# A change to a kernel

A Trainium2 kernel in raw Bass for eight cores. Each change is traced through the code before it is run; then its result is given, and at the end why.

## The inputs

From the reference program:

~~~python
kernel_name = 'mk_prb_d1_jaxref_2048_5848e3'
def setup_inputs(seed: int = 0):
    np.random.seed(seed)
    _w = jnp.asarray
    def _L0_attn_setup():
        import jax, jax.numpy as jnp
        import numpy as np
        HIDDEN = 2048
        NUM_HEADS = 16
        HEAD_DIM = HIDDEN // NUM_HEADS
        SCALE = HEAD_DIM ** (-0.5)
        key = jax.random.key(seed)
        ks = jax.random.split(key, 5)
        B, S = (2, 2048)
        init = HIDDEN ** (-0.5)
        return {'hidden_states': jax.random.normal(ks[0], (B, S, HIDDEN), dtype=jnp.float32), 'Wq': jax.random.normal(ks[1], (HIDDEN, HIDDEN), dtype=jnp.float32) * init, 'Wk': jax.random.normal(ks[2], (HIDDEN, HIDDEN), dtype=jnp.float32) * init, 'Wv': jax.random.normal(ks[3], (HIDDEN, HIDDEN), dtype=jnp.float32) * init, 'Wo': jax.random.normal(ks[4], (HIDDEN, HIDDEN), dtype=jnp.float32) * init}
    _L0_attn_in = _L0_attn_setup()
    def _L0_ffn_setup():
        import jax, jax.numpy as jnp
        import numpy as np
        B_, S, D = (4, 4096, 2048)
        OUT = 2048
        E, R = (8, 16)
        ALPHA = 32.0
        SCALING = ALPHA / R
        key = jax.random.key(seed)
        ks = jax.random.split(key, 6)
        x = jax.random.normal(ks[0], (B_, S, D), dtype=jnp.float32)
        W_base = jax.random.normal(ks[1], (OUT, D), dtype=jnp.float32) * D ** (-0.5)
        b_base = jax.random.normal(ks[2], (OUT,), dtype=jnp.float32) * 0.01
        router_W = jax.random.normal(ks[3], (E, D), dtype=jnp.float32) * D ** (-0.5)
        A = jax.random.normal(ks[4], (E, R, D), dtype=jnp.float32) * D ** (-0.5)
        Bw = jax.random.normal(ks[5], (E, OUT, R), dtype=jnp.float32) * 0.02
        return {'x': x, 'W_base': W_base, 'b_base': b_base, 'router_W': router_W, 'A': A, 'Bw': Bw}
    _L0_ffn_in = _L0_ffn_setup()
    _d = {
        "L0_attn_hidden_states": _L0_attn_in["hidden_states"],
        "L0_attn_Wq": _L0_attn_in["Wq"],
        "L0_attn_Wk": _L0_attn_in["Wk"],
        "L0_attn_Wv": _L0_attn_in["Wv"],
        "L0_attn_Wo": _L0_attn_in["Wo"],
        "L0_ffn_W_base": _L0_ffn_in["W_base"],
        "L0_ffn_b_base": _L0_ffn_in["b_base"],
        "L0_ffn_router_W": _L0_ffn_in["router_W"],
        "L0_ffn_A": _L0_ffn_in["A"],
        "L0_ffn_Bw": _L0_ffn_in["Bw"],
    }
    _x0 = _d["L0_attn_hidden_states"]
    _d["L0_attn_hidden_states"] = jax.random.normal(jax.random.fold_in(jax.random.key(seed), 1), (4, 2048, 2048), dtype=_x0.dtype)
    del _x0
    return _d
~~~

## The kernel

This version passes the check below. Parts that the changes do not touch are left out, as marked.

~~~python
import numpy as np
import ml_dtypes
import concourse.bass as bass
import concourse.mybir as mybir
from contextlib import ExitStack
from concourse.bass_utils import run_bass_kernel_spmd
F32 = mybir.dt.float32
BF16 = mybir.dt.bfloat16
AF = mybir.ActivationFunctionType
ALU = mybir.AluOpType
AX = mybir.AxisListType
D = 2048
S = 2048
SO = 1024
H = 16
E = 8
R = 16
NC_ = 16
TW = 256
NX = S // TW
XT = NC_ * TW
NT = S // 128
ER = E * R
AW = ER + E
WC = NC_ * 128
SCALE = 128.0 ** -0.5
SHIFT = -24.0
EPS = 1e-5
LAG = 3
NP = 5
PRO = (("V", 0), ("V", 1), ("V", 2), ("V", 3), ("K", 0), ("Q", 0), ("V", 4), ("V", 5), ("V", 6), ("V", 7), ("K", 1),
       ("Q", 1), ("V", 8), ("V", 9), ("V", 10), ("V", 11), ("K", 2), ("V", 12), ("V", 13), ("V", 14), ("K", 3),
       ("V", 15))
def pro_evicted(m):
    n = sum(kind == "V" for kind, _ in PRO[:m + 1])
    return n, m + 1 - n
def slot_units(h):
    if h < 15:
        units = [("K", s, 16) for s in range(4)] + [("Q", s, 16) for s in range(2)]
        if h < 12:
            units += [("V", 4 * (h % 4) + i, 16) for i in range(4)]
        return units
    return [("A", t, 4) for t in range(8)] + [("B", 0, 16), ("T", 0, 2), ("B", 1, 16)]
def ticks_after(h, t):
    total = sum(u[2] for u in slot_units(h))
    steps = 15 if 12 <= h < 15 else 16
    return min(total, -(-total * (t + 1) // steps))
def units_ending(h, t):
    out, at = [], 0
    before = ticks_after(h, t - 1) if t > 0 else 0
    for i, u in enumerate(slot_units(h)):
        at += u[2]
        if before < at <= ticks_after(h, t):
            out.append(i)
    return out
UNITS_BEFORE = [sum(10 if k < 12 else 6 for k in range(h)) for h in range(16)]
def turn(h, t):
    return 16 * h + t + max(h - 1, 0) + (1 if h >= 1 and t >= 2 else 0)
def sum_turn(h):
    return 16 * (h + 1) + 2 + h if h < 15 else turn(15, 15) + 1
def build():
    nc = bass.Bass("TRN2", target_bir_lowering=False)
    x_d = nc.dram_tensor("x", [NX, 128, NC_, TW], F32, kind="ExternalInput").ap()
    wq_d = nc.dram_tensor("wq", [H, 128, WC], F32, kind="ExternalInput").ap()
    wk_d = nc.dram_tensor("wk", [H, 128, WC], F32, kind="ExternalInput").ap()
    wv_d = nc.dram_tensor("wv", [4, 4, 128, WC], F32, kind="ExternalInput").ap()
    wo_d = nc.dram_tensor("wo", [NC_, 128, WC], F32, kind="ExternalInput").ap()
    wb_d = nc.dram_tensor("wb", [NC_, 128, WC], F32, kind="ExternalInput").ap()
    aw_d = nc.dram_tensor("aw", [128, NC_ * AW], F32, kind="ExternalInput").ap()
    bw_d = nc.dram_tensor("bw", [ER, D], F32, kind="ExternalInput").ap()
    bb_d = nc.dram_tensor("bb", [128, NC_], F32, kind="ExternalInput").ap()
    eye_d = nc.dram_tensor("eye", [128, 128], BF16, kind="ExternalInput").ap()
    y_d = nc.dram_tensor("y", [D, SO], F32, kind="ExternalOutput").ap()
    with ExitStack() as top:
        EC = top.enter_context
        def sb(name, shape, dt):
            return EC(nc.sbuf_tensor(name, shape, dt))
        xn_s = sb("xn_s", [128, NX * XT], BF16)
        attn_s = sb("attn_s", [128, H * SO], BF16)
        v_s = sb("v_s", [128, 2 * NT * 512], BF16)
        w_s = sb("w_s", [128, 8 * WC], BF16)
        k_s = sb("k_s", [128, 2 * S], BF16)
        q_s = sb("q_s", [128, 2 * SO], BF16)
        p_s = sb("p_s", [128, NP * SO], BF16)
        sum_s = sb("sum_s", [128, 2 * SO], BF16)
        rec_s = sb("rec_s", [128, SO], F32)
        aw_s = sb("aw_s", [128, NC_ * AW], BF16)
        bw_s = sb("bw_s", [ER, D], BF16)
        hm_s = sb("hm_s", [128, SO], BF16)
        ht_s = sb("ht_s", [128, SO], BF16)
        eye_s = sb("eye_s", [128, 128], BF16)
        mean_s = sb("mean_s", [128, 128], BF16)
        ones_s = sb("ones_s", [128, 128], BF16)
        comb_s = sb("comb_s", [128, 128], F32)
        r_s = sb("r_s", [128, NT], F32)
        warm_s = sb("warm_s", [128, 1], F32)
        bb_s = sb("bb_s", [128, NC_], F32)
        mx_s = sb("mx_s", [128, 8], F32)
        mk_s = sb("mk_s", [128, 8 * E], F32)
        c_s = sb("c_s", [128, 3], F32)
        sq_s = attn_s[:, 0:2 * XT]
        scr = attn_s[:, 2 * XT:2 * XT + 16 * TW]
        mp_s = scr[:, 0:2 * TW].bitcast(F32)
        sp_s = scr[:, 2 * TW:4 * TW].bitcast(F32)
        ln_s = scr[:, 4 * TW:6 * TW].bitcast(F32)
        mb_s = scr[:, 6 * TW:8 * TW]
        rb_s = scr[:, 8 * TW:16 * TW]
        stg_s = v_s[:, 0:NT * 512].bitcast(F32)
        P0 = EC(nc.psum_tensor("P0", [128, 1024], F32))
        P1 = EC(nc.psum_tensor("P1", [128, 1024], F32))
        PAV = EC(nc.psum_tensor("PAV", [128, 1024], F32))
        PPJ = EC(nc.psum_tensor("PPJ", [128, 1024], F32))
        PS = (P0, P1)
        def bank(b):
            return (P0, P1, PAV, PPJ)[b // 2][:, (b % 2) * 512:(b % 2 + 1) * 512]
        def sem(name):
            return EC(nc.semaphore(name))
        d_x = [sem(f"d_x{i}") for i in range(2 * NX)]
        d_wv = [sem(f"d_wv{i}") for i in range(4)]
        d_wk = [sem(f"d_wk{i}") for i in range(2)]
        d_wq = [sem(f"d_wq{i}") for i in range(2)]
        d_wo = [sem(f"d_wo{i}") for i in range(8)]
        d_xr = [sem(f"d_xr{i}") for i in range(4)]
        d_y = [sem(f"d_y{i}") for i in range(4)]
        d_aw, d_bw, d_bb, d_eye = (sem(n) for n in ("d_aw", "d_bw", "d_bb", "d_eye"))
        s_const, s_mp, s_mean, s_cen, s_sp, s_r, s_kq, s_xn, s_ev, s_rt, s_coll, s_norm, s_y = (
            sem(n) for n in ("s_const", "s_mp", "s_mean", "s_cen", "s_sp", "s_r", "s_kq", "s_xn", "s_ev", "s_rt",
                             "s_coll", "s_norm", "s_y"))
        a_warm, a_sq, a_ln, a_rstd, a_ev, a_turn, a_rec = (
            sem(n) for n in ("a_warm", "a_sq", "a_ln", "a_rstd", "a_ev", "a_turn", "a_rec"))
        t_m1, t_m2, t_s1, t_s2, t_r, t_pro, t_unit, t_sc, t_av, t_sum, t_base, t_y = (
            sem(n) for n in ("t_m1", "t_m2", "t_s1", "t_s2", "t_r", "t_pro", "t_unit", "t_sc", "t_av", "t_sum",
                             "t_base", "t_y"))
        xn4 = xn_s[:].rearrange("p (t c k) -> p t c k", c=NC_, k=TW)
        def xslice(c, s):
            return xn4[:, 2 * s:2 * s + 2, c, :]
        def xtok(c, t):
            o = (t // 2) * XT + c * TW + (t % 2) * 128
            return xn_s[:, o:o + 128]
        def two(ap):
            return ap.rearrange("p (a b) -> p a b", b=TW)
        def wslot(i):
            return w_s[:, i * WC:(i + 1) * WC]
        def wk(h, c):
            return wslot(4 + 2 * (h % 2))[:, c * 128:(c + 1) * 128]
        def wq(h, c):
            return wslot(5 + 2 * (h % 2))[:, c * 128:(c + 1) * 128]
        def wv(c):
            return w_s[:, c * 512:(c + 1) * 512]
        def kbuf(h):
            return k_s[:, (h % 2) * S:(h % 2 + 1) * S]
        def qbuf(h):
            return q_s[:, (h % 2) * SO:(h % 2 + 1) * SO]
        def vbuf(g, t):
            o = ((g % 2) * NT + t) * 512
            return v_s[:, o:o + 512]
        def pbuf(i):
            return p_s[:, (i % NP) * SO:(i % NP + 1) * SO]
        def sumbuf(h):
            return sum_s[:, (h % 2) * SO:(h % 2 + 1) * SO]
        def ybank(u):
            return bank(((7, 6), (0, 1), (2, 3), (4, 5))[u // 2 % 4][u % 2])
        def xres(u):
            return stg_s[:, (u % 4) * 512:(u % 4 + 1) * 512]
        def yout(u):
            return stg_s[:, (4 + u % 4) * 512:(5 + u % 4) * 512]
        block = EC(nc.Block())
        @block.sync
        def _(e):
            e.dma_start(out=eye_s[:], in_=eye_d).then_inc(d_eye, 16)
            e.dma_start(out=bb_s[:], in_=bb_d).then_inc(d_bb, 16)
            for u in range(32):
                j, s = u // 2, u % 2
                if u == 0:
                    e.wait_ge(t_av, 16 * 12)
                if u >= 4:
                    e.wait_ge(s_y, u - 3)
                e.dma_start(out=two(xres(u)), in_=x_d[2 * s:2 * s + 2, :, j, :].rearrange("t p k -> p t k")
                            ).then_inc(d_xr[u % 4], 16)
        @block.gpsimd
        def _(e):
            def load_x(i):
                for half in range(2):
                    o = i * XT + half * (XT // 2)
                    e.dma_start(out=xn_s[:, o:o + XT // 2].rearrange("p (c k) -> p c k", k=TW),
                                in_=x_d[i, :, half * 8:half * 8 + 8, :]).then_inc(d_x[2 * i + half], 16)
            def load_wv(g):
                for part in range(4):
                    e.dma_start(out=wslot(part), in_=wv_d[g, part]).then_inc(d_wv[part], 16)
            def load_wkq(h):
                e.dma_start(out=wslot(4 + 2 * (h % 2)), in_=wk_d[h]).then_inc(d_wk[h % 2], 16)
                e.dma_start(out=wslot(5 + 2 * (h % 2)), in_=wq_d[h]).then_inc(d_wq[h % 2], 16)
            def load_wo(n):
                src = (wb_d, wo_d)[n % 2][n // 2]
                e.dma_start(out=wslot(n % 8), in_=src).then_inc(d_wo[n % 8], 16)
            load_x(0)
            load_x(1)
            load_wv(0)
            load_wkq(0)
            for i in range(2, NX):
                load_x(i)
            load_wkq(1)
            e.dma_start(out=bw_s[:], in_=bw_d).then_inc(d_bw, 16)
            e.dma_start(out=aw_s[:], in_=aw_d).then_inc(d_aw, 16)
            e.wait_ge(t_pro, len(PRO))
            load_wv(1)
            for h in range(2, H):
                if h >= 3:
# ... lines 209 to 228 left out
        def _(e):
            e.memset(mean_s[:], 1.0 / D)
            e.memset(ones_s[:], 1.0)
            e.memset(comb_s[:], 1.0 / 32)
            e.memset(c_s[:, 0:1], SHIFT)
            e.memset(c_s[:, 1:2], EPS)
            e.memset(c_s[:, 2:3], 0.0).then_inc(s_const, 1)
            def xchunks(i, half):
                o = i * XT + half * (XT // 2)
                return xn_s[:, o:o + XT // 2].rearrange("p (c k) -> p c k", k=TW)
            def rows(buf, i):
                return buf[:, i * TW:(i + 1) * TW].unsqueeze(1).to_broadcast([128, NC_ // 2, TW])
            def mean_parts(i):
                e.wait_ge(t_m1, i + 1)
                if i >= 1:
                    e.wait_ge(t_m2, i)
                e.tensor_copy(mp_s, bank(0)[:, 0:TW]).then_inc(s_mp, 1)
            def centre(i):
                e.wait_ge(t_m2, i + 1)
                if i >= 2:
                    e.wait_ge(s_cen, 2 * i - 2)
                e.tensor_copy(mb_s[:, (i % 2) * TW:(i % 2 + 1) * TW], bank(1)[:, 0:TW]).then_inc(s_mean, 1)
                e.wait_ge(s_mean, i + 1)
                for half in range(2):
                    e.tensor_sub(xchunks(i, half), xchunks(i, half), rows(mb_s, i % 2)).then_inc(s_cen, 1)
            def square_parts(i):
                e.wait_ge(t_s1, i + 1)
                if i >= 1:
                    e.wait_ge(t_s2, i)
                e.tensor_copy(sp_s, bank(2)[:, 0:TW]).then_inc(s_sp, 1)
            def by_token(i):
                e.wait_ge(t_r, i + 1)
                e.tensor_copy(r_s[:, 2 * i:2 * i + 2], bank(3)[:, TW:TW + 2]).then_inc(s_r, 1)
            def evict_kq(kind, s):
                m = PRO.index((kind, s))
                e.wait_ge(t_pro, m + 1)
                e.wait_ge(a_rstd, 2 * s + 2)
                dst = kbuf(0) if kind == "K" else qbuf(0)
                e.tensor_mul(dst[:, s * 512:(s + 1) * 512], bank(4 + m % 4), rb_s[:, s * 512:(s + 1) * 512]
                             ).then_inc(s_kq, 1)
            def scale(i):
                e.wait_ge(t_pro, (6, 6, 12, 12, 17, 17, 22, 22)[i])
                e.wait_ge(a_rstd, i + 1)
                e.wait_ge(a_sq, 2 * i + 2)
                e.wait_ge(s_cen, 2 * i + 2)
                for half in range(2):
                    e.tensor_mul(xchunks(i, half), xchunks(i, half), rows(rb_s, i)).then_inc(s_xn, 1)
            mean_parts(0)
            centre(0)
            mean_parts(1)
            centre(1)
            square_parts(0)
            square_parts(1)
            by_token(0)
            by_token(1)
            mean_parts(2)
            evict_kq("K", 0)
            centre(2)
            evict_kq("Q", 0)
            mean_parts(3)
            square_parts(2)
            centre(3)
            scale(0)
            by_token(2)
            mean_parts(4)
            scale(1)
            square_parts(3)
            centre(4)
            mean_parts(5)
            by_token(3)
            evict_kq("K", 1)
            centre(5)
            square_parts(4)
            mean_parts(6)
            evict_kq("Q", 1)
            centre(6)
            scale(2)
            by_token(4)
            scale(3)
            square_parts(5)
            mean_parts(7)
            centre(7)
            by_token(5)
            square_parts(6)
            square_parts(7)
            evict_kq("K", 2)
            by_token(6)
            scale(4)
            scale(5)
            by_token(7)
            evict_kq("K", 3)
            scale(6)
            scale(7)
            def collapse(g):
                h, t = g // 16, g % 16
                e.wait_ge(a_turn, turn(h, t) + 1)
                if t == 0:
                    if h >= 2:
                        e.wait_ge(t_sum, h - 1)
                    e.tensor_copy(sumbuf(h), pbuf(g)).then_inc(s_coll, 1)
                else:
                    e.wait_ge(s_coll, g)
                    e.tensor_add(sumbuf(h), sumbuf(h), pbuf(g)).then_inc(s_coll, 1)
            def normalise(h):
                e.wait_ge(a_rec, h + 1)
                e.wait_ge(t_av, 16 * (h + 1))
                e.tensor_mul(attn_s[:, h * SO:(h + 1) * SO], PAV[:], rec_s[:]).then_inc(s_norm, 1)
            def evict(h, i):
                kind, idx, _ = slot_units(h)[i]
# ... lines 338 to 375 left out
            for u in range(31):
# ... lines 377 to 381 left out
                e.scalar_tensor_tensor(yout(u), ybank(u), bb_s[:, j:j + 1], xres(u),
                                       ALU.add, ALU.add).then_inc(s_y, 1)
            for half in range(2):
                part = slice(half * TW, (half + 1) * TW)
                e.wait_ge(t_y, 32 + half)
                if half == 0:
                    e.wait_ge(d_xr[3], 16 * 8)
                    e.wait_ge(d_y[3], 16 * 7)
                e.scalar_tensor_tensor(yout(31)[:, part], ybank(31 + half)[:, 0:TW], bb_s[:, 15:16],
                                       xres(31)[:, part], ALU.add, ALU.add).then_inc(s_y, 1)
        @block.scalar
        def _(e):
            e.wait_ge(s_const, 1)
            e.activation(warm_s[:], c_s[:, 2:3], AF.Exp, bias=c_s[:, 2:3]).then_inc(a_warm, 1)
            def square(i):
                for half in range(2):
                    e.wait_ge(s_cen, 2 * i + half + 1)
                    if i >= 2:
                        e.wait_ge(t_s1, i - 1)
                    o, q = i * XT + half * (XT // 2), (i % 2) * XT + half * (XT // 2)
                    e.activation(sq_s[:, q:q + XT // 2], xn_s[:, o:o + XT // 2], AF.Square,
                                 bias=c_s[:, 2:3]).then_inc(a_sq, 1)
            def rstd(i):
                e.wait_ge(t_s2, i + 1)
                if i >= 1:
                    e.wait_ge(a_rstd, i)
                e.activation(ln_s, bank(3)[:, 0:TW], AF.Ln, bias=c_s[:, 1:2]).then_inc(a_ln, 1)
                e.wait_ge(a_ln, i + 1)
                e.activation(rb_s[:, i * TW:(i + 1) * TW], ln_s, AF.Exp, bias=c_s[:, 2:3],
                             scale=-0.5).then_inc(a_rstd, 1)
            def evict_v(*tiles):
                for t in tiles:
                    m = PRO.index(("V", t))
                    e.wait_ge(t_pro, m + 1)
                    e.wait_ge(s_r, t // 2 + 1)
                    e.activation(vbuf(0, t), bank(4 + m % 4), AF.Copy, scale=r_s[:, t:t + 1]).then_inc(a_ev, 1)
            square(0)
            square(1)
            rstd(0)
            rstd(1)
            evict_v(0, 1, 2, 3)
            square(2)
            rstd(2)
            square(3)
            evict_v(4, 5)
            rstd(3)
            square(4)
            evict_v(6, 7)
            rstd(4)
            square(5)
            evict_v(8)
            square(6)
            rstd(5)
            evict_v(9, 10)
            square(7)
            rstd(6)
            evict_v(11)
            rstd(7)
            evict_v(12, 13, 14, 15)
            def recip(h):
                e.wait_ge(t_sum, h + 1)
                if h >= 1:
                    e.wait_ge(s_norm, h)
                e.activation(rec_s[:], PS[sum_turn(h) % 2][:], AF.Ln, bias=c_s[:, 2:3]).then_inc(a_turn, 1)
                e.wait_ge(a_turn, sum_turn(h) + 1)
                e.activation(rec_s[:], rec_s[:], AF.Exp, bias=c_s[:, 2:3], scale=-1.0).then_inc(a_rec, 1)
            for h in range(H):
                for t in range(16):
                    g = 16 * h + t
                    e.wait_ge(t_sc, g + 1)
                    if g >= NP:
                        e.wait_ge(t_av, g - NP + 1)
                        e.wait_ge(s_coll, g - NP + 1)
                    e.activation(pbuf(g), PS[turn(h, t) % 2][:], AF.Exp, bias=c_s[:, 0:1],
                                 scale=SCALE).then_inc(a_turn, 1)
                    if h >= 1 and t == 1:
                        recip(h - 1)
            recip(15)
            for u in range(31):
                j, s = u // 2, u % 2
                e.wait_ge(s_y, u + 1)
                e.dma_start(out=y_d[j * 128:(j + 1) * 128, s * 512:(s + 1) * 512], in_=yout(u)
                            ).then_inc(d_y[u % 4], 16)
            for half in range(2):
                o = SO - 2 * TW + half * TW
                e.wait_ge(s_y, 32 + half)
                e.dma_start(out=y_d[15 * 128:16 * 128, o:o + TW], in_=yout(31)[:, half * TW:(half + 1) * TW]
                            ).then_inc(d_y[3], 16)
            for i in range(4):
                e.wait_ge(d_y[i], 16 * (9 if i == 3 else 8))
        @block.tensor
        def _(e):
            e.wait_ge(s_const, 1)
            def quarter(out, c):
                return out[32 * (c % 4):32 * (c % 4) + 32, 0:TW]
            def mean_parts(i):
                if i >= 1:
                    e.wait_ge(s_mp, i)
                for c in range(NC_):
                    if c % 8 == 0:
                        e.wait_ge(d_x[2 * i + c // 8], 16)
                    last = e.matmul(quarter(bank(0), c), lhsT=mean_s[:, 0:32], rhs=xn4[:, i, c, :],
                                    start=(c < 4), stop=(c >= NC_ - 4), tile_position=(0, 32 * (c % 4)))
                last.then_inc(t_m1, 1)
            def mean(i):
                e.wait_ge(s_mp, i + 1)
                if i >= 1:
                    e.wait_ge(s_mean, i)
                e.matmul(bank(1)[:, 0:TW], lhsT=comb_s[:], rhs=mp_s, start=True, stop=True).then_inc(t_m2, 1)
            def square_parts(i):
                if i >= 1:
                    e.wait_ge(s_sp, i)
                for c in range(NC_):
                    if c % 8 == 0:
                        e.wait_ge(a_sq, 2 * i + c // 8 + 1)
                    o = (i % 2) * XT + c * TW
                    last = e.matmul(quarter(bank(2), c), lhsT=mean_s[:, 0:32], rhs=sq_s[:, o:o + TW],
                                    start=(c < 4), stop=(c >= NC_ - 4), tile_position=(0, 32 * (c % 4)))
                last.then_inc(t_s1, 1)
            def variance(i):
                e.wait_ge(s_sp, i + 1)
                if i >= 1:
                    e.wait_ge(a_ln, i)
                    e.wait_ge(s_r, i)
                e.matmul(bank(3)[:, 0:TW], lhsT=comb_s[:], rhs=sp_s, start=True, stop=True).then_inc(t_s2, 1)
            def by_token(i):
                e.wait_ge(a_rstd, i + 1)
                for k in range(2):
                    o = i * TW + k * 128
                    last = e.matmul(bank(3)[:, TW + k:TW + k + 1], lhsT=rb_s[0:1, o:o + 128], rhs=ones_s[0:1, 0:1],
                                    start=True, stop=True)
                last.then_inc(t_r, 1)
            def pro_bank(m):
                if m >= 4:
                    v, kq = pro_evicted(m - 4)
                    if PRO[m - 4][0] == "V":
                        e.wait_ge(a_ev, v)
                    else:
                        e.wait_ge(s_kq, kq)
                return bank(4 + m % 4)
            def pro_v(t):
                out = pro_bank(PRO.index(("V", t)))
                for c in range(NC_):
                    if c % 8 == 0:
                        e.wait_ge(s_cen, 2 * (t // 2) + c // 8 + 1)
                    last = e.matmul(out, lhsT=xtok(c, t), rhs=wv(c), start=(c == 0), stop=(c == NC_ - 1))
                    if c == NC_ - 1:
                        last.then_inc(t_pro, 1)
                    if c == 7:
                        yield
            def pro_kq(kind, s):
                out = pro_bank(PRO.index((kind, s)))
                e.wait_ge(s_cen, 4 * s + 4)
                w = wk if kind == "K" else wq
                for c in range(NC_):
                    last = e.matmul(two(out), lhsT=w(0, c), rhs=xslice(c, s), start=(c == 0), stop=(c == NC_ - 1))
                    if c == NC_ - 1:
                        last.then_inc(t_pro, 1)
                    if c == 7:
                        yield
            def both(unit):
                for _ in unit:
                    pass
# ... lines 545 to 571 left out
            e.wait_ge(d_wq[0], 16)
            unit = pro_kq("Q", 0)
            next(unit)
            mean(2)
            both(unit)
            unit = pro_v(4)
            next(unit)
            mean_parts(3)
            both(unit)
            square_parts(2)
            mean(3)
            unit = pro_v(5)
            next(unit)
            variance(2)
            both(unit)
            unit = pro_v(6)
            next(unit)
            by_token(2)
            mean_parts(4)
            both(unit)
            unit = pro_v(7)
            next(unit)
            square_parts(3)
            mean(4)
            both(unit)
            variance(3)
            mean_parts(5)
            both(pro_kq("K", 1))
            by_token(3)
            mean(5)
            unit = pro_kq("Q", 1)
            next(unit)
            square_parts(4)
            mean_parts(6)
            both(unit)
            variance(4)
            mean(6)
            both(pro_v(8))
            by_token(4)
            unit = pro_v(9)
            next(unit)
            square_parts(5)
            mean_parts(7)
            both(unit)
            variance(5)
            mean(7)
            both(pro_v(10))
            by_token(5)
            square_parts(6)
            unit = pro_v(11)
            next(unit)
            variance(6)
            both(unit)
            unit = pro_kq("K", 2)
            next(unit)
            square_parts(7)
            both(unit)
            unit = pro_v(12)
            next(unit)
            by_token(6)
            both(unit)
            variance(7)
            both(pro_v(13))
            by_token(7)
            both(pro_v(14))
            both(pro_kq("K", 3))
            both(pro_v(15))
            def base(j, s, out):
                n = 2 * j
                e.wait_ge(d_wo[n % 8], 16 * (n // 8 + 1))
                for c in range(NC_):
                    last = e.matmul(two(out), lhsT=wslot(n % 8)[:, c * 128:(c + 1) * 128], rhs=xslice(c, s),
                                    start=(c == 0), stop=False)
                    if c == NC_ - 1 and s == 1:
                        last.then_inc(t_base, 1)
                    yield
            def fill(h):
                for i, (kind, idx, _) in enumerate(slot_units(h)):
                    n = UNITS_BEFORE[h] + (8 if kind == "T" else i)
                    if kind == "B":
                        e.wait_ge(s_ev, UNITS_BEFORE[15] + 8 + idx)
                        yield from base(0, idx, ybank(idx))
                        continue
                    out = bank(6 + n % 2)
                    if n < 2:
                        e.wait_ge(a_ev, pro_evicted(len(PRO) - 4 + n)[0])
                    else:
                        e.wait_ge(s_ev, n - 1)
# ... lines 660 to 698 left out
                    if kind == "T":
                        e.wait_ge(d_eye, 16)
                        e.wait_ge(s_ev, UNITS_BEFORE[15] + 8)
                        for t in range(8):
                            last = e.transpose(out.bitcast(BF16)[:, t * 128:(t + 1) * 128],
                                               hm_s[:, t * 128:(t + 1) * 128], eye_s[:])
                            if t == 7:
                                last.then_inc(t_unit, 1)
                            if t % 4 == 3:
                                yield
            def scores(h, t):
                if t == 0:
                    if h == 0:
                        e.wait_ge(s_kq, 6)
                        e.wait_ge(s_mean, NX)
                    else:
                        e.wait_ge(s_ev, UNITS_BEFORE[h - 1] + 6)
                if turn(h, t) == 1:
                    e.wait_ge(s_r, NX)
                if turn(h, t) >= 2:
                    e.wait_ge(a_turn, turn(h, t) - 1)
                for s in range(2):
                    last = e.matmul(PS[turn(h, t) % 2][:, s * 512:(s + 1) * 512],
                                    lhsT=kbuf(h)[:, t * 128:(t + 1) * 128], rhs=qbuf(h)[:, s * 512:(s + 1) * 512],
                                    start=True, stop=True)
                last.then_inc(t_sc, 1)
            def weighted(g):
                h, t = g // 16, g % 16
                e.wait_ge(a_turn, turn(h, t) + 1)
                if t == 0:
                    if h == 0:
                        e.wait_ge(a_ev, NT)
                    else:
                        e.wait_ge(s_norm, h)
                        if h % 4 == 0:
# ... lines 734 to 739 left out
            def row_sums(h):
                e.wait_ge(s_coll, 16 * (h + 1))
                e.wait_ge(a_turn, sum_turn(h) - 1)
                for s in range(2):
                    last = e.matmul(PS[sum_turn(h) % 2][:, s * 512:(s + 1) * 512], lhsT=ones_s[:],
                                    rhs=sumbuf(h)[:, s * 512:(s + 1) * 512], start=True, stop=True)
                last.then_inc(t_sum, 1)
# ... lines 747 to 791 left out
            for half in range(2):
                e.wait_ge(s_y, 24 + half)
                out = ybank(31 + half)[:, 0:TW]
                o = SO - 2 * TW + half * TW
# ... lines 796 to 804 left out
def _heads(w):
    w = np.asarray(w, np.float32).reshape(NC_, 128, NC_, 128)
    return np.ascontiguousarray(w.transpose(0, 3, 2, 1)).reshape(NC_, 128, WC)
def kernel(L0_attn_hidden_states, L0_attn_Wq, L0_attn_Wk, L0_attn_Wv,
# ... lines 809 to 811 left out
    B = x.shape[0]
    wv = np.asarray(L0_attn_Wv, np.float32).reshape(4, 512, 4, 4, 128)
    aw = np.concatenate([np.asarray(L0_ffn_A, np.float32).reshape(ER, D),
                         np.asarray(L0_ffn_router_W, np.float32)], axis=0)
    shared = {
        "wq": _heads(L0_attn_Wq),
        "wk": _heads(L0_attn_Wk),
        "wv": np.ascontiguousarray(wv.transpose(0, 2, 4, 3, 1)).reshape(4, 4, 128, WC),
        "wo": _heads(L0_attn_Wo),
        "wb": _heads(L0_ffn_W_base),
        "aw": np.ascontiguousarray(aw.reshape(AW, NC_, 128).transpose(2, 1, 0)).reshape(128, NC_ * AW),
        "bw": np.ascontiguousarray(np.asarray(L0_ffn_Bw, np.float32).transpose(0, 2, 1).reshape(ER, D)),
        "bb": np.ascontiguousarray(np.asarray(L0_ffn_b_base, np.float32).reshape(NC_, 128).T),
        "eye": np.eye(128, dtype=ml_dtypes.bfloat16),
    }
    in_maps = []
    for core in range(2 * B):
        b, g = divmod(core, 2)
        seq = np.roll(x[b], -g * SO, axis=0)
        m = dict(shared)
        m["x"] = np.ascontiguousarray(seq.reshape(NX, TW, NC_, 128).transpose(0, 3, 2, 1))
        in_maps.append(m)
    nc = build()
    res = run_bass_kernel_spmd(nc, in_maps, core_ids=list(range(2 * B)))
    out = np.empty((B, S, D), dtype=np.float32)
    for core in range(2 * B):
        b, g = divmod(core, 2)
# ... lines 839 to 841 left out
~~~

## The check

Each version is built for the chip and then run in the instruction-level simulator with its race detector on. The run must end, and the outputs must be finite and agree with the reference within bounds. A version can fail by a data race, a semaphore race, a deadlock, NaN or inf, wrong values, a read of memory that it has not written, or a refusal by the build. The simulator fills memory that was never written with NaN and refuses most reads of bytes that still belong to an earlier tile.

## Change 1, to the kernel above

~~~diff
--- before.py
+++ after.py
@@ -28,6 +28,8 @@
 EPS = 1e-5
 LAG = 3
 NP = 5
+BY_ROW = (4, 5, 6)
+BY_SUM = (0, 1, 2, 3, 7)
 PRO = (("V", 0), ("V", 1), ("V", 2), ("V", 3), ("K", 0), ("Q", 0), ("V", 4), ("V", 5), ("V", 6), ("V", 7), ("K", 1),
        ("Q", 1), ("V", 8), ("V", 9), ("V", 10), ("V", 11), ("K", 2), ("V", 12), ("V", 13), ("V", 14), ("K", 3),
        ("V", 15))
@@ -70,6 +72,7 @@
     bw_d = nc.dram_tensor("bw", [ER, D], F32, kind="ExternalInput").ap()
     bb_d = nc.dram_tensor("bb", [128, NC_], F32, kind="ExternalInput").ap()
     eye_d = nc.dram_tensor("eye", [128, 128], BF16, kind="ExternalInput").ap()
+    xt_d = nc.dram_tensor("xt", [len(BY_ROW), 128, 2, D], F32, kind="ExternalInput").ap()
     y_d = nc.dram_tensor("y", [D, SO], F32, kind="ExternalOutput").ap()
     with ExitStack() as top:
         EC = top.enter_context
@@ -94,6 +97,11 @@
         comb_s = sb("comb_s", [128, 128], F32)
         r_s = sb("r_s", [128, NT], F32)
         warm_s = sb("warm_s", [128, 1], F32)
+        bn_s = sb("bn_s", [128, 2 * 4 * 6], F32)
+        mv_s = sb("mv_s", [128, 2 * 2 * len(BY_ROW)], F32)
+        lt_s = sb("lt_s", [128, 2], F32)
+        dm_s = sb("dm_s", [128, TW], BF16)
+        dr_s = sb("dr_s", [128, TW], BF16)
         bb_s = sb("bb_s", [128, NC_], F32)
         mx_s = sb("mx_s", [128, 8], F32)
         mk_s = sb("mk_s", [128, 8 * E], F32)
@@ -105,6 +113,7 @@
         ln_s = scr[:, 4 * TW:6 * TW].bitcast(F32)
         mb_s = scr[:, 6 * TW:8 * TW]
         rb_s = scr[:, 8 * TW:16 * TW]
+        xt_s = (attn_s[:, 12 * 1024:16 * 1024], attn_s[:, 0:XT])
         stg_s = v_s[:, 0:NT * 512].bitcast(F32)
         P0 = EC(nc.psum_tensor("P0", [128, 1024], F32))
         P1 = EC(nc.psum_tensor("P1", [128, 1024], F32))
@@ -116,6 +125,7 @@
         def sem(name):
             return EC(nc.semaphore(name))
         d_x = [sem(f"d_x{i}") for i in range(2 * NX)]
+        d_xt = [sem(f"d_xt{i}") for i in range(len(BY_ROW))]
         d_wv = [sem(f"d_wv{i}") for i in range(4)]
         d_wk = [sem(f"d_wk{i}") for i in range(2)]
         d_wq = [sem(f"d_wq{i}") for i in range(2)]
@@ -123,6 +133,7 @@
         d_xr = [sem(f"d_xr{i}") for i in range(4)]
         d_y = [sem(f"d_y{i}") for i in range(4)]
         d_aw, d_bw, d_bb, d_eye = (sem(n) for n in ("d_aw", "d_bw", "d_bb", "d_eye"))
+        s_bn, s_mv, s_dm, s_dr, a_lt, a_rt = (sem(n) for n in ("s_bn", "s_mv", "s_dm", "s_dr", "a_lt", "a_rt"))
         s_const, s_mp, s_mean, s_cen, s_sp, s_r, s_kq, s_xn, s_ev, s_rt, s_coll, s_norm, s_y = (
             sem(n) for n in ("s_const", "s_mp", "s_mean", "s_cen", "s_sp", "s_r", "s_kq", "s_xn", "s_ev", "s_rt",
                              "s_coll", "s_norm", "s_y"))
@@ -197,8 +208,16 @@
             load_x(1)
             load_wv(0)
             load_wkq(0)
-            for i in range(2, NX):
+            load_x(2)
+            load_x(3)
+            for k, i in enumerate(BY_ROW):
+                if k == 1:
+                    e.wait_ge(t_s1, 3)
+                if k == 2:
+                    e.wait_ge(s_mv, 2)
+                e.dma_start(out=xt_s[k % 2].rearrange("p (t w) -> p t w", w=D), in_=xt_d[k]).then_inc(d_xt[k], 16)
                 load_x(i)
+            load_x(7)
             load_wkq(1)
             e.dma_start(out=bw_s[:], in_=bw_d).then_inc(d_bw, 16)
             e.dma_start(out=aw_s[:], in_=aw_d).then_inc(d_aw, 16)
@@ -239,7 +258,7 @@
             def rows(buf, i):
                 return buf[:, i * TW:(i + 1) * TW].unsqueeze(1).to_broadcast([128, NC_ // 2, TW])
             def mean_parts(i):
-                e.wait_ge(t_m1, i + 1)
+                e.wait_ge(t_m1, BY_SUM.index(i) + 1)
                 if i >= 1:
                     e.wait_ge(t_m2, i)
                 e.tensor_copy(mp_s, bank(0)[:, 0:TW]).then_inc(s_mp, 1)
@@ -252,13 +271,39 @@
                 for half in range(2):
                     e.tensor_sub(xchunks(i, half), xchunks(i, half), rows(mb_s, i % 2)).then_inc(s_cen, 1)
             def square_parts(i):
-                e.wait_ge(t_s1, i + 1)
+                e.wait_ge(t_s1, BY_SUM.index(i) + 1)
                 if i >= 1:
                     e.wait_ge(t_s2, i)
                 e.tensor_copy(sp_s, bank(2)[:, 0:TW]).then_inc(s_sp, 1)
             def by_token(i):
-                e.wait_ge(t_r, i + 1)
+                e.wait_ge(t_r, BY_SUM.index(i) + 1)
                 e.tensor_copy(r_s[:, 2 * i:2 * i + 2], bank(3)[:, TW:TW + 2]).then_inc(s_r, 1)
+            def row_moments(i, k):
+                n = BY_ROW.index(i)
+                if k == 0:
+                    e.wait_ge(d_xt[n], 16)
+                if n >= 1:
+                    e.wait_ge(s_mv, 2 * n)
+                for j in range(4):
+                    e.bn_stats(out=bn_s[:, (4 * k + j) * 6:(4 * k + j + 1) * 6],
+                               in_=xt_s[n % 2][:, k * D + j * 512:k * D + (j + 1) * 512]).then_inc(s_bn, 1)
+                e.wait_ge(s_bn, 8 * n + 4 * k + 4)
+                o = 2 * (2 * n + k)
+                e.bn_aggr(out=mv_s[:, o:o + 2], in_=bn_s[:, 24 * k:24 * k + 24]).then_inc(s_mv, 1)
+            def diagonals(i):
+                n = BY_ROW.index(i)
+                e.wait_ge(d_eye, 16)
+                e.wait_ge(s_mv, 2 * n + 2)
+                if n >= 1:
+                    e.wait_ge(t_s2, i)
+                for k in range(2):
+                    o = 2 * (2 * n + k)
+                    e.tensor_scalar(dm_s[:, k * 128:(k + 1) * 128], eye_s[:], mv_s[:, o:o + 1], 1.0,
+                                    ALU.mult, ALU.mult).then_inc(s_dm, 1)
+                e.wait_ge(a_rt, n + 1)
+                for k in range(2):
+                    e.tensor_scalar(dr_s[:, k * 128:(k + 1) * 128], eye_s[:], r_s[:, 2 * i + k:2 * i + k + 1], 1.0,
+                                    ALU.mult, ALU.mult).then_inc(s_dr, 1)
             def evict_kq(kind, s):
                 m = PRO.index((kind, s))
                 e.wait_ge(t_pro, m + 1)
@@ -269,7 +314,8 @@
             def scale(i):
                 e.wait_ge(t_pro, (6, 6, 12, 12, 17, 17, 22, 22)[i])
                 e.wait_ge(a_rstd, i + 1)
-                e.wait_ge(a_sq, 2 * i + 2)
+                if i in BY_SUM:
+                    e.wait_ge(a_sq, 2 * BY_SUM.index(i) + 2)
                 e.wait_ge(s_cen, 2 * i + 2)
                 for half in range(2):
                     e.tensor_mul(xchunks(i, half), xchunks(i, half), rows(rb_s, i)).then_inc(s_xn, 1)
@@ -288,35 +334,35 @@
             mean_parts(3)
             square_parts(2)
             centre(3)
-            scale(0)
+            row_moments(4, 0)
             by_token(2)
-            mean_parts(4)
-            scale(1)
+            row_moments(4, 1)
             square_parts(3)
+            diagonals(4)
             centre(4)
-            mean_parts(5)
             by_token(3)
             evict_kq("K", 1)
+            row_moments(5, 0)
+            evict_kq("Q", 1)
+            row_moments(5, 1)
+            diagonals(5)
             centre(5)
-            square_parts(4)
-            mean_parts(6)
-            evict_kq("Q", 1)
+            scale(0)
+            row_moments(6, 0)
+            row_moments(6, 1)
+            diagonals(6)
             centre(6)
-            scale(2)
-            by_token(4)
-            scale(3)
-            square_parts(5)
+            evict_kq("K", 2)
+            scale(1)
             mean_parts(7)
             centre(7)
-            by_token(5)
-            square_parts(6)
+            scale(2)
+            scale(3)
             square_parts(7)
-            evict_kq("K", 2)
-            by_token(6)
             scale(4)
-            scale(5)
             by_token(7)
             evict_kq("K", 3)
+            scale(5)
             scale(6)
             scale(7)
             def collapse(g):
@@ -397,7 +443,7 @@
                 for half in range(2):
                     e.wait_ge(s_cen, 2 * i + half + 1)
                     if i >= 2:
-                        e.wait_ge(t_s1, i - 1)
+                        e.wait_ge(t_s1, 4 if i == 7 else i - 1)
                     o, q = i * XT + half * (XT // 2), (i % 2) * XT + half * (XT // 2)
                     e.activation(sq_s[:, q:q + XT // 2], xn_s[:, o:o + XT // 2], AF.Square,
                                  bias=c_s[:, 2:3]).then_inc(a_sq, 1)
@@ -406,14 +452,29 @@
                 if i >= 1:
                     e.wait_ge(a_rstd, i)
                 e.activation(ln_s, bank(3)[:, 0:TW], AF.Ln, bias=c_s[:, 1:2]).then_inc(a_ln, 1)
-                e.wait_ge(a_ln, i + 1)
+                e.wait_ge(a_ln, BY_SUM.index(i) + 1)
                 e.activation(rb_s[:, i * TW:(i + 1) * TW], ln_s, AF.Exp, bias=c_s[:, 2:3],
                              scale=-0.5).then_inc(a_rstd, 1)
+            def row_rstd(i):
+                n = BY_ROW.index(i)
+                e.wait_ge(s_mv, 2 * n + 2)
+                if n >= 1:
+                    e.wait_ge(a_rt, n)
+                e.activation(lt_s[:], mv_s[:, 4 * n:4 * n + 4].rearrange("p (k v) -> p k v", v=2)[:, :, 1], AF.Ln,
+                             bias=c_s[:, 1:2]).then_inc(a_lt, 1)
+                e.wait_ge(a_lt, n + 1)
+                e.activation(r_s[:, 2 * i:2 * i + 2], lt_s[:], AF.Exp, bias=c_s[:, 2:3], scale=-0.5).then_inc(a_rt, 1)
+            def spread_rstd(i):
+                e.wait_ge(t_s2, i + 1)
+                e.activation(rb_s[:, i * TW:(i + 1) * TW], bank(2)[:, 0:TW], AF.Copy).then_inc(a_rstd, 1)
             def evict_v(*tiles):
                 for t in tiles:
                     m = PRO.index(("V", t))
                     e.wait_ge(t_pro, m + 1)
-                    e.wait_ge(s_r, t // 2 + 1)
+                    if t // 2 in BY_SUM:
+                        e.wait_ge(s_r, BY_SUM.index(t // 2) + 1)
+                    else:
+                        e.wait_ge(a_rt, BY_ROW.index(t // 2) + 1)
                     e.activation(vbuf(0, t), bank(4 + m % 4), AF.Copy, scale=r_s[:, t:t + 1]).then_inc(a_ev, 1)
             square(0)
             square(1)
@@ -424,20 +485,22 @@
             rstd(2)
             square(3)
             evict_v(4, 5)
+            row_rstd(4)
             rstd(3)
-            square(4)
+            spread_rstd(4)
             evict_v(6, 7)
-            rstd(4)
-            square(5)
+            row_rstd(5)
             evict_v(8)
-            square(6)
-            rstd(5)
+            spread_rstd(5)
             evict_v(9, 10)
+            row_rstd(6)
+            evict_v(11)
+            spread_rstd(6)
+            evict_v(12)
             square(7)
-            rstd(6)
-            evict_v(11)
+            evict_v(13)
             rstd(7)
-            evict_v(12, 13, 14, 15)
+            evict_v(14, 15)
             def recip(h):
                 e.wait_ge(t_sum, h + 1)
                 if h >= 1:
@@ -476,7 +539,7 @@
                 return out[32 * (c % 4):32 * (c % 4) + 32, 0:TW]
             def mean_parts(i):
                 if i >= 1:
-                    e.wait_ge(s_mp, i)
+                    e.wait_ge(s_mp, BY_SUM.index(i))
                 for c in range(NC_):
                     if c % 8 == 0:
                         e.wait_ge(d_x[2 * i + c // 8], 16)
@@ -484,25 +547,28 @@
                                     start=(c < 4), stop=(c >= NC_ - 4), tile_position=(0, 32 * (c % 4)))
                 last.then_inc(t_m1, 1)
             def mean(i):
-                e.wait_ge(s_mp, i + 1)
+                e.wait_ge(s_mp, BY_SUM.index(i) + 1)
                 if i >= 1:
                     e.wait_ge(s_mean, i)
                 e.matmul(bank(1)[:, 0:TW], lhsT=comb_s[:], rhs=mp_s, start=True, stop=True).then_inc(t_m2, 1)
             def square_parts(i):
+                n = BY_SUM.index(i)
                 if i >= 1:
-                    e.wait_ge(s_sp, i)
+                    e.wait_ge(s_sp, n)
+                if i == 7:
+                    e.wait_ge(a_rstd, 7)
                 for c in range(NC_):
                     if c % 8 == 0:
-                        e.wait_ge(a_sq, 2 * i + c // 8 + 1)
+                        e.wait_ge(a_sq, 2 * n + c // 8 + 1)
                     o = (i % 2) * XT + c * TW
                     last = e.matmul(quarter(bank(2), c), lhsT=mean_s[:, 0:32], rhs=sq_s[:, o:o + TW],
                                     start=(c < 4), stop=(c >= NC_ - 4), tile_position=(0, 32 * (c % 4)))
                 last.then_inc(t_s1, 1)
             def variance(i):
-                e.wait_ge(s_sp, i + 1)
+                e.wait_ge(s_sp, BY_SUM.index(i) + 1)
                 if i >= 1:
-                    e.wait_ge(a_ln, i)
-                    e.wait_ge(s_r, i)
+                    e.wait_ge(a_ln, BY_SUM.index(i))
+                    e.wait_ge(s_r, BY_SUM.index(i))
                 e.matmul(bank(3)[:, 0:TW], lhsT=comb_s[:], rhs=sp_s, start=True, stop=True).then_inc(t_s2, 1)
             def by_token(i):
                 e.wait_ge(a_rstd, i + 1)
@@ -511,6 +577,15 @@
                     last = e.matmul(bank(3)[:, TW + k:TW + k + 1], lhsT=rb_s[0:1, o:o + 128], rhs=ones_s[0:1, 0:1],
                                     start=True, stop=True)
                 last.then_inc(t_r, 1)
+            def spread(i):
+                n = BY_ROW.index(i)
+                e.wait_ge(s_mean, i)
+                e.wait_ge(s_dm, 2 * n + 2)
+                e.matmul(bank(1)[:, 0:TW], lhsT=ones_s[:], rhs=dm_s[:], start=True, stop=True).then_inc(t_m2, 1)
+                e.wait_ge(s_sp, 4)
+                e.wait_ge(a_rstd, i)
+                e.wait_ge(s_dr, 2 * n + 2)
+                e.matmul(bank(2)[:, 0:TW], lhsT=ones_s[:], rhs=dr_s[:], start=True, stop=True).then_inc(t_s2, 1)
             def pro_bank(m):
                 if m >= 4:
                     v, kq = pro_evicted(m - 4)
@@ -587,55 +662,45 @@
             unit = pro_v(6)
             next(unit)
             by_token(2)
-            mean_parts(4)
             both(unit)
             unit = pro_v(7)
             next(unit)
             square_parts(3)
-            mean(4)
             both(unit)
             variance(3)
-            mean_parts(5)
-            both(pro_kq("K", 1))
+            unit = pro_kq("K", 1)
+            next(unit)
+            spread(4)
+            both(unit)
             by_token(3)
-            mean(5)
-            unit = pro_kq("Q", 1)
-            next(unit)
-            square_parts(4)
-            mean_parts(6)
-            both(unit)
-            variance(4)
-            mean(6)
+            both(pro_kq("Q", 1))
             both(pro_v(8))
-            by_token(4)
             unit = pro_v(9)
             next(unit)
-            square_parts(5)
+            spread(5)
+            both(unit)
+            both(pro_v(10))
+            both(pro_v(11))
+            unit = pro_kq("K", 2)
+            next(unit)
+            spread(6)
+            both(unit)
+            both(pro_v(12))
             mean_parts(7)
-            both(unit)
-            variance(5)
+            unit = pro_v(13)
+            next(unit)
             mean(7)
-            both(pro_v(10))
-            by_token(5)
-            square_parts(6)
-            unit = pro_v(11)
-            next(unit)
-            variance(6)
-            both(unit)
-            unit = pro_kq("K", 2)
+            both(unit)
+            both(pro_v(14))
+            unit = pro_kq("K", 3)
             next(unit)
             square_parts(7)
             both(unit)
-            unit = pro_v(12)
-            next(unit)
-            by_token(6)
-            both(unit)
             variance(7)
-            both(pro_v(13))
+            unit = pro_v(15)
+            next(unit)
             by_token(7)
-            both(pro_v(14))
-            both(pro_kq("K", 3))
-            both(pro_v(15))
+            both(unit)
             def base(j, s, out):
                 n = 2 * j
                 e.wait_ge(d_wo[n % 8], 16 * (n // 8 + 1))
@@ -714,7 +779,7 @@
                     else:
                         e.wait_ge(s_ev, UNITS_BEFORE[h - 1] + 6)
                 if turn(h, t) == 1:
-                    e.wait_ge(s_r, NX)
+                    e.wait_ge(s_r, len(BY_SUM))
                 if turn(h, t) >= 2:
                     e.wait_ge(a_turn, turn(h, t) - 1)
                 for s in range(2):
@@ -829,6 +894,8 @@
         b, g = divmod(core, 2)
         seq = np.roll(x[b], -g * SO, axis=0)
         m = dict(shared)
+        m["xt"] = np.ascontiguousarray(np.stack([seq[i * TW:(i + 1) * TW].reshape(2, 128, D).transpose(1, 0, 2)
+                                                 for i in BY_ROW]))
         m["x"] = np.ascontiguousarray(seq.reshape(NX, TW, NC_, 128).transpose(0, 3, 2, 1))
         in_maps.append(m)
     nc = build()
~~~

### Trace

1. The diff, hunk by hunk.
   - Constants `BY_ROW = (4, 5, 6)` and `BY_SUM = (0, 1, 2, 3, 7)`; new DRAM input `xt` `[3, 128, 2, 2048]`.
   - New SBUF `bn_s`, `mv_s`, `lt_s`, `dm_s`, `dr_s`; `xt_s` is a pair of views of `attn_s`.
   - Semaphores `d_xt[0..2]`, `s_bn`, `s_mv`, `s_dm`, `s_dr`, `a_lt`, `a_rt`.
   - GpSimd queue: `xt` loads between `load_x(3)` and `load_x(7)`, with waits on `t_s1` and `s_mv`.
   - Vector: counts through `BY_SUM.index`; new `row_moments`, `diagonals`; new order.
   - Scalar: new `row_rstd`, `spread_rstd`; new order.
   - Tensor: new `spread` on banks 1 and 2; `mean_parts`, `mean`, `square_parts`, `variance`, `by_token` dropped for tiles 4 to 6.
   - `scores` waits `s_r >= 5`; the host packs `xt`.

2. Space, in bytes per partition. Before: `xn_s` 65536, `attn_s`, `v_s` and `w_s` 98304, `k_s` 8192, `q_s` 4096, `p_s` 10240, `sum_s` 4096, `rec_s` 4096, `aw_s` 4352, `bw_s` 4096, `hm_s` and `ht_s` 4096, three 256-byte squares 768, `comb_s` 512, small ones 432: 208816. Added: 192 + 48 + 8 + 512 + 512 = 1272, giving 210088. The Trainium skill's SBUF page puts the usable part near 208 KiB, 212992, so about 2900 bytes remain for padding.

3. Views. `sq_s` is `attn_s` columns 0 to 8191, `scr` 8192 to 12287. `xt_s[0]` is 12288 to 16383, free until head 12. `xt_s[1]` is 0 to 4095, the even half of `sq_s`. Could the load for tile 5 overwrite live squares? It waits `t_s1 >= 3`, so `square_parts(2)`, the last even user, has finished; tiles 3 and 7 use the odd half. The load for tile 6 reuses `xt_s[0]` after `s_mv >= 2`, and both aggregations follow their `s_bn` waits. These overlaps are closed. F32 to BF16 is a cast, issued from GpSimd, where casts belong.

4. Row statistics counts. `row_moments(4,0)` waits `d_xt[0] >= 16`, then `s_bn >= 4`; `(4,1)` waits 8; `(5,0)` waits `s_mv >= 2` and `s_bn >= 12`; `(6,1)` waits `s_bn >= 24` and writes `mv_s` columns 10 and 11 of 12. Each `bn_stats` takes 512 elements. `row_rstd` picks column 1 of each pair, shape `[128, 2]`, and writes `r_s[:, 8:10]` for tile 4. `lt_s` reuse waits on `a_rt`; the diagonals wait for `a_rt` before reading `r_s`, and `evict_v` waits on it too. Writers precede readers.

5. Banks. `spread(4)` writes bank 1 after `s_mean >= 4`, so `centre(3)` has copied it out, and bank 2 after `s_sp >= 4` and `a_rstd >= 4`. `spread(5)` waits `a_rstd >= 5`, so `spread_rstd(4)` has read bank 2. `square_parts(7)` waits `a_rstd >= 7`; `mean(7)` waits `s_mean >= 7`. Bank 3: `variance(7)` waits `a_ln >= 4` and `s_r >= 4`, and those four counts are tiles 0 to 3. `dm_s` and `dr_s` reuse waits `t_s2 >= i`. No two engines meet in a bank here.

6. Do `t_m2` and `t_s2` still count tiles? `t_m2`: mean 0 to 3, spread 4 to 6, mean 7. `t_s2`: variance 0 to 3, spread 4 to 6, variance 7. `a_rstd` has the same order. `t_m1`, `t_s1`, `s_mp`, `s_sp`, `t_r`, `s_r` and `a_ln` reach 5, matching `BY_SUM.index(7) + 1`.

7. Could the new order lock up? PE is halfway through K1 at `spread(4)`, needing `s_dr >= 2` and `a_rstd >= 4`. Vector's `diagonals(4)` needs `a_rt >= 1`; Scalar's `row_rstd(4)` follows `evict_v(4, 5)`, which needs `s_r >= 3`, given by `by_token(2)` earlier on Vector. `rstd(3)` needs `variance(3)`, already issued ahead of K1. Next, `spread(5)` needs `row_rstd(5)` after `evict_v(6, 7)`, whose `s_r >= 4` comes from `by_token(3)`, before `row_moments(5, 0)`. `spread(6)` needs `evict_v(9, 10)`, whose `pro_v(9)` and `pro_v(10)` are issued earlier on PE. The GpSimd stalls depend only on loads already issued. No cycle appears.

8. Removed waits. The old PE `mean_parts(i)` held `e.wait_ge(d_x[2 * i + c // 8], 16)`, the only printed wait on `d_x`. For tiles 4, 5 and 6 it is now never called. What then orders the load of `xn_s` tile 4 before its first access? That access is `centre(4)`: `e.tensor_sub(xchunks(i, half), xchunks(i, half), rows(mb_s, i % 2))`, which reads and writes columns 16384 to 20479 of `xn_s`. Its waits are `t_m2 >= 5`, `s_cen >= 6` and `s_mean >= 5`.

9. Following `t_m2 >= 5` back: `spread(4)` waits `s_mean >= 4` and `s_dm >= 2`; `s_dm` comes from `diagonals(4)`, which waits `d_eye` and `s_mv >= 2`; `s_mv` comes from `row_moments(4, ·)`, which waits `d_xt[0]`. That semaphore belongs to the separate `xt` copy in `attn_s`. The loads of `x` tile 4 increment `d_x[8]` and `d_x[9]`, which nothing on this chain waits for.

10. Might queue order supply it? The `xt[0]` DMA is issued before `load_x(4)`, so its completion says nothing about a later DMA. The Trainium skill's DMA page says DMAs on one queue are not ordered in completion and only the full semaphore count shows that data landed. `d_xt[1]` is first waited on in `row_moments(5, 0)`, after `centre(4)` on Vector. The GpSimd queue's `t_s1` and `s_mv` waits order DMA issue after compute, not the reverse.

11. The PE lines left out before Q0 are unaltered by the diff, and the old tile 4 load was covered by `mean_parts(4)` in the printed part; an unseen wait there cannot be excluded, but nothing printed supplies it. Tiles 5 and 6 have the same hole with `d_x[10]` to `d_x[13]`. Tile 7 keeps its wait through `mean_parts(7)`.

12. Weighing. Space, bank reuse, counts and progress all close. The open fault is the DMA write of `xn_s` tile 4 against Vector's in-place subtract in `centre(4)`, unordered on every schedule, so a race detector should report it regardless of whether the data happens to land in time. It should come ahead of any wrong values. Forecast: a data race on `xn_s`.

Verdict before the run: it fails with a data race (chance of passing: 4 in 100).

### Result

The version failed with a data race.

~~~text
RaceCondition: Single-core race (core 0)
READ(xn_s) without proper synchronization with prior op WRITE(xn_s) that updates d_x8 to 16, but this READ only waited on d_x8 >= 0. The prior op is SDMA packets on SWDGE queue 0 (qPoolDynamic) engines 0,1,2,3,4,5,6,7,8,9,10,11,12,13,14,15 (#15 on engine 0).
Prior Instruction I-126 :  PL DMACopy out=[dt.bfloat16@xn_s_set+16384:[[32768, 128], [1, 2048]]] in=[dt.float32@x_set+2097152:[[4096, 128], [1, 2048]]] queue=qPoolDynamic mode=Copy oob_is_err=True cce_op=AluOpType.bypass single_packet=False ant_dge_precooked=False  update:S[d_x8]+=16
Current Instruction I-345 : DVE TensorTensor out=[dt.bfloat16@xn_s_set+16384:[[32768, 128], [1, 2048]]] in=[dt.bfloat16@xn_s_set+16384:[[32768, 128], [1, 2048]], dt.bfloat16@attn_s_set+9728:[[16384, 128], [0, 8], [1, 256]]] op=AluOpType.subtract  update:S[s_cen]++1
~~~

## Trying a fix

Step 8 found this fault. Message: the unordered write is `load_x(4)`, half 0, counted by `d_x8`; the access is `centre(4)`'s first `tensor_sub` at `xn_s+16384`. The repair supplies waits for `d_x[8]` to `d_x[13]`, one per half, covering the holes for tiles 5 and 6 from step 11.

~~~diff
--- before.py
+++ after.py
@@ -270,4 +270,6 @@
                 e.wait_ge(s_mean, i + 1)
                 for half in range(2):
+                    if i in BY_ROW:
+                        e.wait_ge(d_x[2 * i + half], 16)
                     e.tensor_sub(xchunks(i, half), xchunks(i, half), rows(mb_s, i % 2)).then_inc(s_cen, 1)
             def square_parts(i):
~~~

Each half of tiles 4 to 6 is now waited for at its full 16 before Vector touches it, and later readers follow `s_cen`. No count or byte changes. The new waits cannot lock: the loads depend only on `t_s1` at 3 and `s_mv` at 2, both reached before the subtracts that need them. Remaining risk lies in a fault hidden by the first, such as the row statistics instructions or their values. Chance of passing: 88 in 100.

The patched version passed the check.

The run confirms that the six half-tile waits leave no reported race and no lock-up, and that outputs stay within bounds; the patched version was not run on a chip. The patch cures the fault, with each subtract ordered behind its own load. It keeps the whole change and gives up only the freedom to subtract before the load lands. The waits for tiles 5 and 6 were not tested alone. No other printed place needs mending.

## Why change 1 failed

The rule comes from the message and the Trainium skill's DMA page: an access that needs the bytes a DMA writes must be ordered behind that DMA's completion, which here its full count shows.

Before the change, the wait on `d_x` in the tensor queue's `mean_parts` protected `centre` through `t_m1`, `s_mp`, `mean` and `t_m2`.

On a chip the subtract could use stale bytes, or the DMA could land afterwards and overwrite the centred values. Nothing that `centre(4)` waits for covers that load, so harm is possible; not run.

The trace in hindsight. Steps 8 to 10 decided it, and they hold: the removed `d_x` wait, the chain back to `d_xt[0]`, and the queue order, which does not replace it here.

Step 11 rested partly on left-out tensor lines; the reported wait level of 0 settles that nothing there covered `d_x8`. Its extension to tiles 5 and 6 agrees with the code, though the message names only tile 4.

The space, bank, count and deadlock doubts closed in steps 2 to 7 are borne out by the patched version, within the simulator's check.

To carry over. When a change replaces the path that computes a statistic from one copy of the data with a path reading another copy, list the DMA waits that left with the old path. Check that each use of the original copy, in place or not, is still ordered, directly or through a chain of other semaphores, behind the full count of that copy's own load.
